# A change to a kernel

A Trainium2 kernel in raw Bass. Each change is traced through the code before it is run; then its result is given, and at the end why.

## The inputs

From the reference program:

~~~python
kernel_name = 'mk_decoder_postln_d1_seqx_r8_56c187'
~~~

The reference program's inputs, by name, type and shape:

~~~text
x: float32 [16, 128, 128]
ctx_1024: float32 [16, 128, 128]
L0_attn_W_Q: float32 [16, 64, 128]
L0_attn_b_Q: float32 [16, 64]
L0_attn_W_K: float32 [16, 64, 128]
L0_attn_b_K: float32 [16, 64]
L0_attn_W_V: float32 [16, 64, 128]
L0_attn_b_V: float32 [16, 64]
L0_attn_W_O: float32 [16, 128, 64]
L0_attn_b_O: float32 [128]
L0_xattn_Wq: float32 [1024, 128]
L0_xattn_bq: float32 [1024]
L0_xattn_Wk: float32 [1024, 128]
L0_xattn_bk: float32 [1024]
L0_xattn_Wv: float32 [1024, 128]
L0_xattn_bv: float32 [1024]
L0_xattn_Wo: float32 [128, 1024]
L0_xattn_bo: float32 [128]
L0_ffn_routing_token: float32 [128]
L0_ffn_light_gamma: float32 [128]
L0_ffn_light_w1: float32 [128, 64]
L0_ffn_light_b1: float32 [64]
L0_ffn_light_w2: float32 [64, 128]
L0_ffn_light_b2: float32 [128]
L0_ffn_heavy_gamma: float32 [128]
L0_ffn_heavy_w1: float32 [128, 512]
L0_ffn_heavy_b1: float32 [512]
L0_ffn_heavy_w2: float32 [512, 128]
L0_ffn_heavy_b2: float32 [128]
~~~

## The kernel

This version passes the check below. Parts that the changes do not touch are left out, as marked.

~~~python
from contextlib import ExitStack
import concourse.bass as bass
from concourse import mybir
B, T, D = 16, 128, 128
H, DH = 16, 64
HD = H * DH
NC = HD // 128
HALF = T // 2
IH, J, K = 2, 4, 8
FH, FL = 512, 64
NF = FH // 128 + 1
GB = 4
BANK = 512
EPS = 1e-5
NG = B // GB
def build(nc, x_nat, x_t, ctx_t, w_qk, w_v, w_o, b_qk, b_v, b_o,
          w2_q, w2_k, w2_v, w2_o, b2_q, b2_k, b2_v, b2_o,
          w_up, g_light, g_heavy, w_down, w_down_light, b_up, bd_light, bd_heavy,
          ident_in, perm_in, mask_in, out):
    fp32 = mybir.dt.float32
    fp32r = mybir.dt.float32r
    ALU = mybir.AluOpType
    ACT = mybir.ActivationFunctionType
    AX = mybir.AxisListType
    ctx = ExitStack()
    with ctx:
        def sb(name, shape, dtype=fp32):
            return ctx.enter_context(nc.sbuf_tensor(name, shape, dtype))
        def sem(name):
            return ctx.enter_context(nc.semaphore(name))
# ... lines 31 to 36 left out
        wo2 = sb("wo2", [128, K * D])
# ... lines 38 to 48 left out
        bdl_row = sb("bdl_row", [128, D])
        bdh_row = sb("bdh_row", [128, D])
        gam = sb("gam", [128, 2])
        ident = sb("ident", [128, 128])
        perm = sb("perm", [128, 128])
        mask = sb("mask", [128, K])
        minus_half = sb("minus_half", [128, 4])
        eps = sb("eps", [128, 4])
        xg, xg_hi, xg_lo = sb("xg", [128, GB * T]), sb("xg_hi", [128, GB * T], fp32r), sb("xg_lo", [128, GB * T], fp32r)
        cg, cg_hi, cg_lo = sb("cg", [128, GB * T]), sb("cg_hi", [128, GB * T], fp32r), sb("cg_lo", [128, GB * T], fp32r)
        xres = [sb(f"xres{i}", [T, D]) for i in range(2)]
        qt = sb("qt", [128, NC * GB * T])
        kt = sb("kt", [128, NC * GB * T])
# ... lines 62 to 66 left out
        pt = sb("pt", [T, H * T])
        ot = sb("ot", [128, NC * T])
        t1 = sb("t1", [T, D])
        st1 = sb("st1", [T, 6])
        mv1 = sb("mv1", [T, 2])
        ve1 = sb("ve1", [T, 1])
        rs1 = sb("rs1", [T, 1])
        x1 = sb("x1", [T, D])
        x1b = [sb(f"x1b{i}", [T, D]) for i in range(2)]
        x1t = sb("x1t", [128, T])
        qb = sb("qb", [128, HALF * 2 * H])
        kt2 = sb("kt2", [128, GB * H * HALF])
        v2s = sb("v2s", [T, HD])
        v2 = sb("v2", [128, J * 2 * IH * DH])
        s2 = sb("s2", [128, IH * K * H])
        mx2 = sb("mx2", [128, IH * K])
        sum2 = sb("sum2", [128, IH * K])
        inv2 = sb("inv2", [128, IH * K])
        pb = sb("pb", [128, IH * J * 2 * K * H])
        ot2 = sb("ot2", [128, K * H * 8])
        t2 = sb("t2", [T, D])
        st2 = sb("st2", [T, 6])
        mv2 = sb("mv2", [T, 2])
        ve2 = sb("ve2", [T, 1])
        rs2 = sb("rs2", [T, 1])
        x2 = sb("x2", [T, D])
        sq = sb("sq", [T, D])
        ss = sb("ss", [T, 1])
        ssm = sb("ssm", [T, 1])
        rn = sb("rn", [T, 1])
        xn = sb("xn", [T, D])
        x2b = sb("x2b", [T, B * D])
        xnt = sb("xnt", [128, B * T])
        ht = [qt[:, c * GB * T:(c + 1) * GB * T] for c in range(NF)]
        t3 = sb("t3", [T, GB * D])
        st3 = sb("st3", [T, GB * 6])
        mv3 = sb("mv3", [T, GB * 2])
        ve3 = sb("ve3", [T, GB])
        rs3 = sb("rs3", [T, GB])
        wqk, wv, wk2, wv2 = pb, pt, ot2, v2
        ps = ctx.enter_context(nc.psum_tensor("ps", [128, 8 * BANK], fp32))
        def bank(n, cols=BANK, banks=1):
            return ps[:, n * BANK:n * BANK + (banks - 1) * BANK + cols]
        T_BANK = [7, 0, 1, 6]
        V_BANK = [7, 0]
        PV_BANK = [1, 6]
        S_BANK = [7, 0, 1, 6]
        V2, O, PT2, X1T, PV2, Q2, O2, S2 = [2, 3], 4, 5, 2, [3, 4], [5, 2], 3, 4
        BLOCK_BANKS = {"A": [3, 4, 5, 2], "B": [2, 3, 4, 5], "C": [2, 3, 4, 5], "D": [2, 3, 4, 5],
                       "E": [2, 3, 4, 5], "F": [2, 3, 4, 5]}
        def dve_count(group, blk, r):
            return 8 * group + 2 * "ABCD".index(blk) + r + 1
        def k2_dve_count(group, blk, r):
            return 4 * group + 2 * "EF".index(blk) + r + 1
        def k2_act_count(group, blk, r):
            return 4 * group + 2 * "EF".index(blk) + r - 1
        def k2_half(c, h2, pp, kt2, src):
            return (kt2[64 * pp:64 * pp + 64, :].rearrange("p (b g t) -> p b g t", b=GB, g=H)[:, :, 2 * c + h2, :],
                    src.rearrange("p (b e t) -> p b e t", b=GB, e=2)[64 * h2:64 * h2 + 64, :, pp, :])
        def ot2_half(ih):
            return (ot2[:].rearrange("p (k h e) -> p k h e", k=K, h=H)[:, :, :, ih * J:(ih + 1) * J].rearrange("p k h j -> p j k h"),
                    bank(PV2[ih]).rearrange("p (j k h) -> p j k h", j=J, k=K))
        def act_count(group, blk, r):
            return 8 * group + 2 * "ABCD".index(blk) + r - 1
        H_BANK, X2T_BANK, Y_BANK = [0, 1], 6, 7
        in_xres = [sem(f"in_xres{i}") for i in range(2)]
# ... lines 133 to 140 left out
        in_perm = sem("in_perm")
        in_wk2 = sem("in_wk2")
        in_wq2 = sem("in_wq2")
        in_bqk2 = sem("in_bqk2")
        in_wv2 = sem("in_wv2")
        in_bv2 = sem("in_bv2")
        in_mask = sem("in_mask")
        in_wo2 = sem("in_wo2")
        in_bo2 = sem("in_bo2")
        in_ffn = sem("in_ffn")
        v2_moved = sem("v2_moved")
        out_stored = sem("out_stored")
        x_hi, x_lo, c_hi, c_lo, w_hi, w_lo = (sem(n) for n in ("x_hi", "x_lo", "c_hi", "c_lo", "w_hi", "w_lo"))
# ... lines 154 to 163 left out
        q2_ready, v2s_ready, s2_ready = (sem(n) for n in ("q2_ready", "v2s_ready", "s2_ready"))
        mx2_ready, sub2_ready, exp2_ready, sum2_ready, inv2_ready, p2_ready = (
            sem(n) for n in ("mx2_ready", "sub2_ready", "exp2_ready", "sum2_ready", "inv2_ready", "p2_ready"))
        pb_ready, ot2_by_act, ot2_by_dve = sem("pb_ready"), sem("ot2_by_act"), sem("ot2_by_dve")
        sum2x_ready, stats2_ready, mv2_ready, ve2_ready, rs2_ready = (
            sem(n) for n in ("sum2x_ready", "stats2_ready", "mv2_ready", "ve2_ready", "rs2_ready"))
        x2_ready, ss_ready, ssm_ready, rn_ready, xn_ready, xnt_ready, x2b_ready = (
            sem(n) for n in ("x2_ready", "ss_ready", "ssm_ready", "rn_ready", "xn_ready", "xnt_ready", "x2b_ready"))
        zeroed, half_set, bq_scaled, wup_scaled, bd_summed = (sem(n) for n in ("zeroed", "half_set", "bq_scaled", "wup_scaled", "bd_summed"))
        ht_ready, y_read, stats3_ready, mv3_ready, ve3_ready, rs3_ready, out_ready = (
            sem(n) for n in ("ht_ready", "y_read", "stats3_ready", "mv3_ready", "ve3_ready", "rs3_ready", "out_ready"))
        block = ctx.enter_context(nc.Block())
        FIRST_LOOPED, LAST_LOOPED, LAST = 3, 14, B + 1
        def run_steps(eng, step):
            for s in range(FIRST_LOOPED):
                step(s, s // 2, s // GB, s % GB, s < B, 1 <= s <= B, s >= 2)
            with eng.Fori(0, (LAST_LOOPED + 1 - FIRST_LOOPED) // GB) as i:
                for n in range(FIRST_LOOPED, FIRST_LOOPED + GB):
                    step(GB * i + n, GB // 2 * i + n // 2, i + n // GB, n % GB, True, True, True)
            for s in range(LAST_LOOPED + 1, LAST):
                step(s, s // 2, s // GB, s % GB, s < B, 1 <= s <= B, s >= 2)
        SPLITS = ([(wqk, wqk_hi, wqk_lo, u, in_wqk[u]) for u in range(4)] + [(wv, wv_hi, wv_lo, u, in_wv) for u in range(2)] +
# ... lines 186 to 188 left out
        def _(sp):
            sp.dma_start(xg[:], x_t[0]).then_inc(in_xg, 16)
            for u in range(4):
                sp.dma_start(wqk[:, u * BANK:(u + 1) * BANK], w_qk[:, u * BANK:(u + 1) * BANK]).then_inc(in_wqk[u], 16)
            sp.dma_start(wv[:, 0:HD], w_v).then_inc(in_wv, 16)
            sp.dma_start(cg[:], ctx_t[0]).then_inc(in_cg, 16)
            for tile, src, s_in in ((wk2[:], w2_k, in_wk2), (bk2[:], b2_k, in_bqk2), (bq2[:], b2_q, in_bqk2),
                                    (ident[:], ident_in, in_ident), (wv2[:], w2_v, in_wv2), (bv[:], b_v, in_bv),
                                    (wo[:], w_o, in_wo), (perm[:], perm_in, in_perm), (wq2[:], w2_q, in_wq2),
                                    (xres[1][:], x_nat[1], in_xres[1]), (mask[:], mask_in, in_mask), (wo2[:], w2_o, in_wo2)):
                sp.dma_start(tile, src).then_inc(s_in, 16)
            def step(s, h, g, phase, a, bc, d):
                b_par = 1 - phase % 2
                if phase == 3 and not isinstance(s, int):
                    sp.wait_ge(x_lo, g + 1)
                    sp.dma_start(xg[:], x_t[bass.ds(g + 1, 1)].rearrange("g p t -> p (g t)")).then_inc(in_xg, 16)
                    sp.wait_ge(c_lo, g + 1)
                    sp.dma_start(cg[:], ctx_t[bass.ds(g + 1, 1)].rearrange("g p t -> p (g t)")).then_inc(in_cg, 16)
                if a and bc and not (isinstance(s, int) and s == B - 1):
                    sp.wait_ge(sum1_ready, s)
                    sp.dma_start(xres[b_par][:], x_nat[bass.ds(s + 1, 1)].rearrange("b p t -> p (b t)")).then_inc(in_xres[b_par], 16)
                if bc:
                    if d:
                        sp.wait_ge(mm_pv2, 2 * s - 2)
                    else:
                        sp.wait_ge(v2s_ready, 2 * s)
                    for j in range(J):
                        for pp in range(2):
                            for ih in range(IH):
                                first = pp * HALF + ih * K * J + j
                                col = ((j * 2 + pp) * IH + ih) * DH
                                sp.dma_start(v2[:, col:col + DH],
                                             v2s[first:first + (K - 1) * J + 1:J, :].rearrange("k (g d) -> k g d", g=H)
                                             ).then_inc(v2_moved, 16)
            run_steps(sp, step)
            with sp.Fori(0, B // GB) as g:
                sp.wait_ge(out_ready, g + 1)
                sp.dma_start(out[bass.ds(g * GB, GB)].rearrange("b t d -> t b d"),
                             x2b[:, bass.ds(g * (GB * D), GB * D)].rearrange("t (b d) -> t b d", b=GB)
                             ).then_inc(out_stored, 16)
            sp.wait_ge(out_stored, 16 * (B // GB))
        @block.gpsimd
        def _(pool):
            nc.gpsimd.memset(minus_half[:], -0.5).then_inc(half_set, 1)
            nc.gpsimd.memset(eps[:], EPS).then_inc(half_set, 1)
            nc.gpsimd.memset(qb[:], 0.0).then_inc(zeroed, 1)
            pool.dma_start(bo_row[:], b_o.partition_broadcast(128)).then_inc(in_bo, 16)
            pool.dma_start(bo2_row[:], b2_o.partition_broadcast(128)).then_inc(in_bo2, 16)
            pool.dma_start(bv2_row[:], b2_v.partition_broadcast(128)).then_inc(in_bv2, 16)
            for tile, src in ((bdl_row[:], bd_light.partition_broadcast(128)), (bdh_row[:], bd_heavy.partition_broadcast(128)),
                              (gam[:, 0:1], g_light), (gam[:, 1:2], g_heavy), (wup[:], w_up),
                              (wdn[:], w_down), (wdl[:], w_down_light), (bup[:], b_up)):
                pool.dma_start(tile, src).then_inc(in_ffn, 16)
            pool.wait_ge(in_bo, 16)
            pool.wait_ge(in_ffn, 8 * 16)
            nc.gpsimd.tensor_tensor(bdl_row[:], bdl_row[:], bdh_row[:], ALU.add).then_inc(bd_summed, 1)
            pool.wait_ge(bd_summed, 1)
            pool.wait_ge(half_set, 2)
            pool.wait_ge(in_bo2, 16)
            s2v = s2[:].rearrange("p (i g) -> p i g", g=H)
            def softmax2(s):
                pool.wait_ge(mx2_ready, s - 1)
                nc.gpsimd.tensor_tensor(s2v, s2v, mx2[:].unsqueeze(2).to_broadcast([128, IH * K, H]),
                                        ALU.subtract).then_inc(sub2_ready, 1)
                pool.wait_ge(inv2_ready, s - 1)
                nc.gpsimd.tensor_tensor(s2v, s2v, inv2[:].unsqueeze(2).to_broadcast([128, IH * K, H]),
                                        ALU.mult).then_inc(p2_ready, 1)
            def rstd2(s):
                pool.wait_ge(mv2_ready, s - 1)
                nc.gpsimd.tensor_tensor(ve2[:], mv2[:, 1:2], eps[:, 0:1], ALU.add).then_inc(ve2_ready, 1)
                pool.wait_ge(ve2_ready, s - 1)
                nc.gpsimd.tensor_tensor(rs2[:], ve2[:], minus_half[:, 0:1], ALU.pow).then_inc(rs2_ready, 1)
            def rms2(s):
                pool.wait_ge(ssm_ready, s - 1)
                nc.gpsimd.tensor_tensor(rn[:], ssm[:], minus_half[:, 0:1], ALU.pow).then_inc(rn_ready, 1)
                nc.gpsimd.tensor_tensor(x2b[:, bass.ds((s - 2) * D, D)], x2[:], bdl_row[:], ALU.add).then_inc(x2b_ready, 1)
            def step(s, h, g, phase, a, bc, d):
                par, b_par = phase % 2, 1 - phase % 2
                if a:
                    pool.wait_ge(in_xres[par], 16 * (h + 1))
                    nc.gpsimd.tensor_tensor(xres[par][:], xres[par][:], bo_row[:], ALU.add).then_inc(xres_ready, 1)
                if d:
                    softmax2(s)
                if bc:
                    pool.wait_ge(mv1_ready, s)
                    nc.gpsimd.tensor_tensor(ve1[:], mv1[:, 1:2], eps[:, 0:1], ALU.add).then_inc(ve1_ready, 1)
                    pool.wait_ge(ve1_ready, s)
                    nc.gpsimd.tensor_tensor(rs1[:], ve1[:], minus_half[:, 0:1], ALU.pow).then_inc(rs1_ready, 1)
                    pool.wait_ge(x1_ready, s)
                    nc.gpsimd.tensor_tensor(x1b[b_par][:], x1[:], bo2_row[:], ALU.add).then_inc(x1b_ready, 1)
                for half in range(2):
                    if a:
                        pool.wait_ge(inv_ready, 2 * s + half + 1)
                        ph = p[:, half * 8 * T:(half + 1) * 8 * T].rearrange("q (h k) -> q h k", h=8)
                        nc.gpsimd.tensor_tensor(ph, ph, row_inv[:, 8 * half:8 * half + 8].unsqueeze(2).to_broadcast([T, 8, T]),
                                                ALU.mult).then_inc(p_ready, 1)
                if d:
                    rstd2(s)
                    rms2(s)
# ... lines 288 to 299 left out
        def _(act):
            act.dma_start(bqk[:], b_qk).then_inc(in_bqk, 16)
            act.dma_start(xres[0][:], x_nat[0]).then_inc(in_xres[0], 16)
            def split_hi(n):
                tile, hi, _, u, loaded = SPLITS[n]
                act.wait_ge(loaded, 16)
                nc.scalar.activation(hi[:, u * BANK:(u + 1) * BANK], tile[:, u * BANK:(u + 1) * BANK], ACT.Copy).then_inc(w_hi, 1)
            def x_high(group):
                act.wait_ge(in_xg, 16 * group + 16)
                nc.scalar.activation(xg_hi[:], xg[:], ACT.Copy).then_inc(x_hi, 1)
            def c_high(group):
                act.wait_ge(in_cg, 16 * group + 16)
                nc.scalar.activation(cg_hi[:], cg[:], ACT.Copy).then_inc(c_hi, 1)
            def qk_out(group, blk):
                for r in (2, 3):
                    u = 4 * "ABCD".index(blk) + r
                    dst = (qt if u < NC else kt)[:, (u % NC) * GB * T:(u % NC + 1) * GB * T]
                    act.wait_ge(mm_qk, 16 * group + u + 1)
                    nc.scalar.activation(dst, bank(BLOCK_BANKS[blk][r]), ACT.Identity, bias=bqk[:, u:u + 1],
                                         scale=DH ** -0.5 if u < NC else 1.0).then_inc(qk_by_act, 1)
            def k2_out(group, blk):
                for r in (2, 3):
                    c = 4 * "EF".index(blk) + r
                    act.wait_ge(mm_k2, 8 * group + c + 1)
                    for h2 in range(2):
                        for pp in range(2):
                            dst, src = k2_half(c, h2, pp, kt2, bank(BLOCK_BANKS[blk][r]))
                            last = nc.scalar.activation(dst, src, ACT.Identity, bias=bk2[64 * h2:64 * h2 + 64, c:c + 1])
                    last.then_inc(k2_by_act, 1)
            def exp2(s):
                act.wait_ge(sub2_ready, s - 1)
                nc.scalar.activation(s2[:], s2[:], ACT.Exp, scale=DH ** -0.5).then_inc(exp2_ready, 1)
            def regrouped(s):
                act.wait_ge(mm_pv2, 2 * (s - 2) + 1)
                dst, src = ot2_half(0)
                nc.scalar.activation(dst, src, ACT.Copy).then_inc(ot2_by_act, 1)
            def normed_x2(s):
                act.wait_ge(rn_ready, s - 1)
                nc.scalar.activation(xn[:], x2[:], ACT.Copy, scale=rn[:, 0:1]).then_inc(xn_ready, 1)
            def x2_transposed(s, where):
                act.wait_ge(mm_x2t, s - 1)
                nc.scalar.activation(xnt[:, bass.ds((s - 2) * T, T)], bank(where, T), ACT.Copy).then_inc(xnt_ready, 1)
            def step(s, h, g, phase, a, bc, d):
                par, b_par = phase % 2, 1 - phase % 2
                def transposed(u):
                    act.wait_ge(mm_t, 4 * s - 4 + u + 1)
                    nc.scalar.activation(pt[:, u * BANK:(u + 1) * BANK], bank(T_BANK[u]), ACT.Copy).then_inc(pt_ready, 1)
                def exponentials(q):
                    act.wait_ge(max_ready, 4 * s + q + 1)
                    for pos in range(4):
                        hd = 8 * (q // 2) + 2 * pos + q % 2
                        last = nc.scalar.activation(p[:, hd * T:(hd + 1) * T], bank(S_BANK[q])[:, pos * T:(pos + 1) * T], ACT.Exp,
                                                    bias=neg_max[:, hd:hd + 1], accum_out=row_sum[:, hd:hd + 1])
                    last.then_inc(exp_ready, 1)
# ... lines 354 to 400 left out
                if phase == 3 and not static:
                    act.wait_ge(mm_v, 2 * s + 2)
                    x_high(g + 1)
                if d:
# ... lines 405 to 412 left out
                    split_hi(9)
                if phase == 3 and not static:
                    qk_out(g + 1, "B")
                if phase == 0 and a:
                    if static and s == 0:
                        act.wait_ge(in_bqk2, 32)
                    k2_out(g, "E")
            run_steps(act, step)
            act.wait_ge(in_ffn, 8 * 16)
            for g in range(B // GB):
                for c in range(NF):
                    if (g, c) == (0, 0):
                        exp2(LAST)
# ... lines 426 to 434 left out
                    m = 128 if c < NF - 1 else FL
                    act.wait_ge(mm_h, NF * g + c + 1)
                    nc.scalar.activation(ht[c][0:m, :], bank(H_BANK[(NF * g + c) % 2])[0:m, :], ACT.Gelu,
                                         bias=bup[0:m, c:c + 1]).then_inc(ht_ready, 1)
        @block.vector
        def _(dve):
# ... lines 441 to 444 left out
            def split_lo(n):
                tile, hi, lo, u, _ = SPLITS[n]
                cols = slice(u * BANK, (u + 1) * BANK)
                dve.wait_ge(w_hi, n + 1)
                nc.vector.tensor_tensor(lo[:, cols], tile[:, cols], hi[:, cols].bitcast(fp32), ALU.subtract).then_inc(w_lo, 1)
            def x_low(group):
                dve.wait_ge(x_hi, group + 1)
                nc.vector.tensor_tensor(xg_lo[:], xg[:], xg_hi[:].bitcast(fp32), ALU.subtract).then_inc(x_lo, 1)
            def c_low(group):
                dve.wait_ge(c_hi, group + 1)
                nc.vector.tensor_tensor(cg_lo[:], cg[:], cg_hi[:].bitcast(fp32), ALU.subtract).then_inc(c_lo, 1)
            def qk_out(group, blk):
                for r in (0, 1):
                    u = 4 * "ABCD".index(blk) + r
                    dst = (qt if u < NC else kt)[:, (u % NC) * GB * T:(u % NC + 1) * GB * T]
                    dve.wait_ge(mm_qk, 16 * group + u + 1)
                    nc.vector.tensor_scalar(dst, bank(BLOCK_BANKS[blk][r]), DH ** -0.5 if u < NC else 1.0, bqk[:, u:u + 1],
                                            ALU.mult, ALU.add).then_inc(qk_by_dve, 1)
            def k2_out(group, blk):
                for r in (0, 1):
                    c = 4 * "EF".index(blk) + r
                    dve.wait_ge(mm_k2, 8 * group + c + 1)
                    for h2 in range(2):
                        for pp in range(2):
                            dst, src = k2_half(c, h2, pp, kt2, bank(BLOCK_BANKS[blk][r]))
                            last = nc.vector.tensor_scalar(dst, src, bk2[64 * h2:64 * h2 + 64, c:c + 1], None, ALU.add)
                    last.then_inc(k2_by_dve, 1)
            def regrouped(s):
                dve.wait_ge(mm_pv2, 2 * (s - 2) + 2)
                dst, src = ot2_half(1)
                nc.vector.tensor_copy(dst, src).then_inc(ot2_by_dve, 1)
            def max2(s):
                dve.wait_ge(s2_ready, s - 1)
                nc.vector.reduce_max(mx2[:], s2v, AX.X).then_inc(mx2_ready, 1)
            def sums2(s):
                dve.wait_ge(exp2_ready, s - 1)
                nc.vector.reduce_sum(sum2[:], s2v, AX.X).then_inc(sum2_ready, 1)
                dve.wait_ge(sum2_ready, s - 1)
                nc.vector.reciprocal(inv2[:], sum2[:]).then_inc(inv2_ready, 1)
            def block_diagonal(s, ih):
                dve.wait_ge(mm_pt2, s - 1)
                o = pb[:, ih * 1024:(ih + 1) * 1024].rearrange("p (q k h) -> p q k h", q=2 * J, k=K)
                i = bank(PT2)[:, ih * 128:(ih + 1) * 128].rearrange("p (q h) -> p q h", h=H)
                nc.vector.tensor_tensor(o, i.unsqueeze(2).to_broadcast([128, 2 * J, K, H]),
                                        mask[:].unsqueeze(1).unsqueeze(3).to_broadcast([128, 2 * J, K, H]),
                                        ALU.mult).then_inc(pb_ready, 1)
            def stats2(s, par):
                dve.wait_ge(mm_o2, s - 1)
                dve.wait_ge(x1b_ready, s - 1)
                nc.vector.tensor_tensor(t2[:], bank(O2, D), x1b[par][:], ALU.add).then_inc(sum2x_ready, 1)
                dve.wait_ge(sum2x_ready, s - 1)
                nc.vector.bn_stats(st2[:], t2[:]).then_inc(stats2_ready, 1)
                dve.wait_ge(bq_scaled, 1)
                dve.wait_ge(stats2_ready, s - 1)
                nc.vector.bn_aggr(mv2[:], st2[:]).then_inc(mv2_ready, 1)
            def x2_out(s):
                dve.wait_ge(rs2_ready, s - 1)
                nc.vector.tensor_scalar(x2[:], t2[:], mv2[:, 0:1], rs2[:, 0:1], ALU.subtract, ALU.mult).then_inc(x2_ready, 1)
                dve.wait_ge(x2_ready, s - 1)
                nc.vector.tensor_tensor_reduce(out=sq[:], in0=x2[:], in1=x2[:], scale=1.0, scalar=0.0,
                                               op0=ALU.mult, op1=ALU.add, accum_out=ss[:, 0:1]).then_inc(ss_ready, 1)
                dve.wait_ge(ss_ready, s - 1)
                nc.vector.tensor_scalar(ssm[:], ss[:], 1e-24, None, ALU.max).then_inc(ssm_ready, 1)
            def step(s, h, g, phase, a, bc, d):
                par, b_par = phase % 2, 1 - phase % 2
                static = isinstance(s, int)
                def q2_out(u):
                    dve.wait_ge(mm_q2, 2 * s - 2 + u + 1)
                    src = bank(Q2[u]).rearrange("p (c e t) -> p c e t", c=4, e=2)
                    for h2 in range(2):
                        rows = slice(64 * h2, 64 * h2 + 64)
                        for pp in range(2):
                            o = qb[64 * pp:64 * pp + 64, :].rearrange("p (t e h) -> p t e h", e=2, h=H)[:, :, pp, 8 * u + h2:8 * u + 8:2]
                            last = nc.vector.tensor_tensor(o, src[rows, :, pp, :].rearrange("p c t -> p t c"),
                                                           bq2[rows, 4 * u:4 * u + 4].unsqueeze(1).to_broadcast([64, HALF, 4]), ALU.add)
                    last.then_inc(q2_ready, 1)
                def score_max(q):
                    first = 8 * (q // 2) + q % 2
                    dve.wait_ge(mm_s, 4 * s + q + 1)
                    nc.vector.reduce_max(neg_max[:, first:first + 7:2], bank(S_BANK[q]).rearrange("p (h k) -> p h k", h=4),
                                         AX.X, negate=True).then_inc(max_ready, 1)
                if static and s == 0:
                    x_low(0)
# ... lines 528 to 579 left out
                if bc:
                    dve.wait_ge(rs1_ready, s)
                    nc.vector.tensor_scalar(x1[:], t1[:], mv1[:, 0:1], rs1[:, 0:1], ALU.subtract, ALU.mult).then_inc(x1_ready, 1)
                if a:
                    score_max(1)
# ... lines 585 to 589 left out
                if phase == 3 and not static:
                    x_low(g + 1)
                if phase == 0 and a and bc:
                    c_low(g)
                if bc:
                    if static and s == 1:
                        dve.wait_ge(zeroed, 1)
                        dve.wait_ge(in_bqk2, 32)
                    q2_out(0)
                if d:
                    regrouped(s)
                if a:
                    dve.wait_ge(exp_ready, 4 * s + 2)
                    nc.vector.reciprocal(row_inv[:, 0:8], row_sum[:, 0:8]).then_inc(inv_ready, 1)
# ... lines 604 to 610 left out
                if d:
                    stats2(s, par)
                if d:
                    x2_out(s)
                if bc:
                    dve.wait_ge(mm_s2, s)
                    sp2 = bank(S2, BANK, 2).rearrange("p (i g j) -> p i g j", g=H, j=J)
                    for j in range(J):
                        last = nc.vector.tensor_copy(s2[32 * j:32 * j + 32, :].rearrange("p (i g) -> p i g", g=H),
                                                    sp2[32 * j:32 * j + 32, :, :, j])
                    last.then_inc(s2_ready, 1)
                if static and s == 0:
                    split_lo(8)
                    split_lo(9)
                    dve.wait_ge(in_bqk2, 32)
                if phase == 0 and a:
                    k2_out(g, "E")
                if phase == 3 and not static:
                    qk_out(g + 1, "B")
                if static and s == 1:
                    dve.wait_ge(in_ffn, 8 * 16)
                    nc.vector.tensor_scalar(wup[:, 0:FH], wup[:, 0:FH], gam[:, 1:2], D ** 0.5, ALU.mult, ALU.mult).then_inc(wup_scaled, 1)
                    nc.vector.tensor_scalar(wup[:, FH:FH + FL], wup[:, FH:FH + FL], gam[:, 0:1], D ** 0.5, ALU.mult, ALU.mult).then_inc(wup_scaled, 1)
            run_steps(dve, step)
            def norm3(g):
                t3v = t3[:].rearrange("p (b d) -> p b d", b=GB)
                dve.wait_ge(x2b_ready, GB * (g + 1))
                dve.wait_ge(mm_y, g + 1)
                if g:
                    dve.wait_ge(out_ready, g)
                nc.vector.tensor_tensor(t3[:], bank(Y_BANK), x2b[:, g * (GB * D):(g + 1) * (GB * D)], ALU.add).then_inc(y_read, 1)
                dve.wait_ge(y_read, g + 1)
                for bb in range(GB):
                    last = nc.vector.bn_stats(st3[:, 6 * bb:6 * bb + 6], t3v[:, bb, :])
                last.then_inc(stats3_ready, 1)
                dve.wait_ge(stats3_ready, g + 1)
                for bb in range(GB):
                    last = nc.vector.bn_aggr(mv3[:, 2 * bb:2 * bb + 2], st3[:, 6 * bb:6 * bb + 6])
                last.then_inc(mv3_ready, 1)
                dve.wait_ge(rs3_ready, g + 1)
                for bb in range(GB):
                    col = (g * GB + bb) * D
                    last = nc.vector.tensor_scalar(x2b[:, col:col + D], t3v[:, bb, :], mv3[:, 2 * bb:2 * bb + 1],
                                                   rs3[:, bb:bb + 1], ALU.subtract, ALU.mult)
                last.then_inc(out_ready, 1)
# ... lines 656 to 667 left out
        def _(pe):
            def product3(out_cols, w_hi_cols, w_lo_cols, m_hi, m_lo):
                nc.tensor.matmul(out_cols, w_hi_cols, m_hi, start=True, stop=False)
                nc.tensor.matmul(out_cols, w_hi_cols, m_lo, start=False, stop=False)
                return nc.tensor.matmul(out_cols, w_lo_cols, m_hi, start=False, stop=True)
            def project_qk(group, blk, before):
                for r in range(4):
                    u = 4 * "ABCD".index(blk) + r
                    before(r)
                    cols = slice(u * 128, (u + 1) * 128)
                    product3(bank(BLOCK_BANKS[blk][r]), wqk_hi[:, cols], wqk_lo[:, cols], xg_hi[:], xg_lo[:]).then_inc(mm_qk, 1)
            def project_k2(group, blk, before):
                for r in range(4):
                    c = 4 * "EF".index(blk) + r
                    before(r)
                    cols = slice(c * 128, (c + 1) * 128)
                    product3(bank(BLOCK_BANKS[blk][r]), wk2_hi[:, cols], wk2_lo[:, cols], cg_hi[:], cg_lo[:]).then_inc(mm_k2, 1)
            def transpose_p2(s):
                pe.wait_ge(p2_ready, s - 1)
                for ih in range(IH):
                    last = nc.tensor.transpose(bank(PT2)[:, ih * 128:(ih + 1) * 128], s2[:, ih * 128:(ih + 1) * 128], ident[:])
                last.then_inc(mm_pt2, 1)
            def weighted_v2(s, ih):
                pe.wait_ge(pb_ready, 2 * (s - 2) + ih + 1)
                for q in range(2 * J):
                    pp = q % 2
                    last = nc.tensor.matmul(bank(PV2[ih])[64 * pp:64 * pp + 64, (q // 2) * 128:(q // 2 + 1) * 128],
                                            v2[:, (q * IH + ih) * DH:(q * IH + ih + 1) * DH],
                                            pb[:, (ih * 2 * J + q) * 128:(ih * 2 * J + q + 1) * 128], start=True, stop=True)
                last.then_inc(mm_pv2, 1)
            def project_o2(s):
                pe.wait_ge(ot2_by_act, s - 1)
                pe.wait_ge(ot2_by_dve, s - 1)
                for k in range(K):
                    last = nc.tensor.matmul(bank(O2, D), ot2[:, k * 128:(k + 1) * 128], wo2[:, k * D:(k + 1) * D],
                                            start=k == 0, stop=k == K - 1)
                last.then_inc(mm_o2, 1)
            def transpose_x2(s, where):
                pe.wait_ge(xn_ready, s - 1)
                nc.tensor.transpose(bank(where, T), xn[:], ident[:]).then_inc(mm_x2t, 1)
            def step(s, h, g, phase, a, bc, d):
                par, b_par = phase % 2, 1 - phase % 2
                static = isinstance(s, int)
                late = not static or s > 2
                def read(r, before):
                    group, blk = before
                    if r < 2:
                        pe.wait_ge(qk_by_dve, dve_count(group, blk, r))
                    else:
                        pe.wait_ge(qk_by_act, act_count(group, blk, r))
                def read_k2(r, blk):
                    if r < 2:
                        pe.wait_ge(k2_by_dve, k2_dve_count(g, blk, r))
                    else:
                        pe.wait_ge(k2_by_act, k2_act_count(g, blk, r))
                def ring_wait(r):
                    if phase == 0 and a:
                        read(r, (g, "D"))
                    elif phase == 1 and a:
                        read_k2(r, "F")
                    elif r == 1 and late:
                        pe.wait_ge(sum2x_ready, s - 2)
                    elif r == 2:
                        pe.wait_ge(s2_ready, s - 1)
                def transpose_p(u):
                    if u % 2 == 0:
                        pe.wait_ge(p_ready, 2 * s - 2 + u // 2 + 1)
                    for i in range(4):
                        hd = 4 * u + i
                        last = nc.tensor.transpose(bank(T_BANK[u])[:, i * T:(i + 1) * T], p[:, hd * T:(hd + 1) * T], ident[:])
                    last.then_inc(mm_t, 1)
# ... lines 739 to 829 left out
                def project_q2(u):
                    for c in range(4):
                        last = nc.tensor.matmul(bank(Q2[u])[:, c * T:(c + 1) * T],
                                                wq2[:, (4 * u + c) * 128:(4 * u + c + 1) * 128], x1t[:], start=True, stop=True)
                    last.then_inc(mm_q2, 1)
# ... lines 835 to 855 left out
                if d:
                    pe.wait_ge(in_wo2, 16)
                    project_o2(s)
                if phase == 3 and not static:
                    read(1, (g + 1, "A"))
                    read(2, (g + 1, "A"))
                if bc:
                    pe.wait_ge(sum1_ready, s)
                    pe.wait_ge(q2_ready, 2 * s)
                    if phase == 1:
                        read_k2(1, "F")
                        read_k2(3, "F")
                    for i in range(IH * K):
                        last = nc.tensor.matmul(bank(S2, BANK, 2)[:, i * H * J:(i + 1) * H * J],
                                                qb[:, i * 128:(i + 1) * 128],
                                                kt2[:].rearrange("p (b g t) -> p b g t", b=GB, g=H)[:, (phase - 1) % GB, :, J * i:J * i + J], start=True, stop=True)
                    last.then_inc(mm_s2, 1)
                if phase == 3 and not static:
                    def before_b(r):
                        if r == 0:
                            read(3, (g + 1, "A"))
                        elif r == 1:
                            pe.wait_ge(sum2x_ready, s - 1)
                        else:
                            pe.wait_ge(s2_ready, s)
                    project_qk(g + 1, "B", before_b)
                if phase == 0 and a:
# ... lines 883 to 885 left out
                    def before_e(r):
                        if static and s == 0:
                            read(r, (0, "D"))
                        elif r == 1:
                            pe.wait_ge(sum2x_ready, s - 1)
                        elif r >= 2:
                            pe.wait_ge(s2_ready, s)
                    project_k2(g, "E", before_e)
            run_steps(pe, step)
            def up(g, c):
                m = 128 if c < NF - 1 else FL
                nc.tensor.matmul(bank(H_BANK[(NF * g + c) % 2])[0:m, :], wup[:, c * 128:c * 128 + m],
                                 xnt[:, g * (GB * T):(g + 1) * (GB * T)], start=True, stop=True).then_inc(mm_h, 1)
# ... lines 899 to 930 left out
def kernel(x, ctx_1024, L0_attn_W_Q, L0_attn_b_Q, L0_attn_W_K, L0_attn_b_K, L0_attn_W_V, L0_attn_b_V, L0_attn_W_O,
# ... lines 932 to 935 left out
    import concourse.bacc as bacc
    from concourse.bass_utils import run_bass_kernel_spmd
    def a(z):
        return np.ascontiguousarray(np.asarray(z))
    def chunks(z):
        return a(np.asarray(z).reshape(-1, 128).T)
    order = np.arange(T).reshape(IH, J, 2, K).transpose(2, 0, 3, 1).reshape(-1)
    perm = np.zeros((T, T), np.float32)
    perm[order, np.arange(T)] = 1.0
    mask = np.zeros((128, K), np.float32)
    mask[np.arange(128), np.arange(128) // H] = 1.0
    x = np.asarray(x)
    c = np.asarray(ctx_1024)
    b_up = np.zeros((128, NF), np.float32)
    b_up[:, 0:NF - 1] = np.asarray(L0_ffn_heavy_b1).reshape(NF - 1, 128).T
    b_up[0:FL, NF - 1] = np.asarray(L0_ffn_light_b1)
    arrays = {
        "x_nat": a(x),
# ... lines 954 to 974 left out
        "b_up": b_up,
        "bd_light": a(L0_ffn_light_b2),
        "bd_heavy": a(L0_ffn_heavy_b2),
        "ident_in": np.eye(128, dtype=np.float32),
        "perm_in": perm,
        "mask_in": mask,
    }
    nc = bacc.Bacc("TRN2", target_bir_lowering=False, num_devices=1)
    args = {n: nc.dram_tensor(n, z.shape, mybir.dt.from_np(z.dtype), kind="ExternalInput").ap() for n, z in arrays.items()}
    out = nc.dram_tensor("out", (B, T, D), mybir.dt.float32, kind="ExternalOutput").ap()
    build(nc, out=out, **args)
    r = run_bass_kernel_spmd(nc, [arrays], core_ids=[0])
    return r.results[0]["out"]
~~~

## The check

Each version is built for the chip and then run in the instruction-level simulator with its race detector on. The run must end, and the outputs must be finite and agree with the reference within bounds. A version can fail by a data race, a semaphore race, a deadlock, NaN or inf, wrong values, a read of memory that it has not written, or a refusal by the build. The simulator fills memory that was never written with NaN and refuses most reads of bytes that still belong to an earlier tile. The race detector takes semaphore waits and drains, with what follows from them, as order. Queue order serves between TensorE's matmuls and transposes, except in the row-tile case below; on another engine it does not order a compute instruction's write after an earlier compute instruction's read, whatever the distance. It also counts as data races, when nothing orders them, two engines on one PSUM bank and 32-partition quadrant, reads included; two matmuls from different row tiles of one tiling mode into one bank and quadrant; and two Pool instructions in which different Q7 cores both read or both write the same 16 partitions, the cores being counted from each operand's start partition. A wait on an engine's compute instruction covers its earlier compute instructions. Most reads of SBUF or PSUM bytes last written under another tensor's name are refused, padding included.

## Change 1, to the kernel above

~~~diff
--- before.py
+++ after.py
@@ -16,7 +16,7 @@
 def build(nc, x_nat, x_t, ctx_t, w_qk, w_v, w_o, b_qk, b_v, b_o,
           w2_q, w2_k, w2_v, w2_o, b2_q, b2_k, b2_v, b2_o,
           w_up, g_light, g_heavy, w_down, w_down_light, b_up, bd_light, bd_heavy,
-          ident_in, perm_in, mask_in, out):
+          ident_in, perm_in, mask_in, own_j_in, out):
     fp32 = mybir.dt.float32
     fp32r = mybir.dt.float32r
     ALU = mybir.AluOpType
@@ -52,6 +52,7 @@
         ident = sb("ident", [128, 128])
         perm = sb("perm", [128, 128])
         mask = sb("mask", [128, K])
+        own_j = sb("own_j", [128, J])
         minus_half = sb("minus_half", [128, 4])
         eps = sb("eps", [128, 4])
         xg, xg_hi, xg_lo = sb("xg", [128, GB * T]), sb("xg_hi", [128, GB * T], fp32r), sb("xg_lo", [128, GB * T], fp32r)
@@ -74,16 +75,16 @@
         x1 = sb("x1", [T, D])
         x1b = [sb(f"x1b{i}", [T, D]) for i in range(2)]
         x1t = sb("x1t", [128, T])
-        qb = sb("qb", [128, HALF * 2 * H])
-        kt2 = sb("kt2", [128, GB * H * HALF])
+        qt2 = sb("qt2", [128, HALF * H])
+        kb = sb("kb", [128, GB * HALF * 2 * H])
         v2s = sb("v2s", [T, HD])
         v2 = sb("v2", [128, J * 2 * IH * DH])
         s2 = sb("s2", [128, IH * K * H])
         mx2 = sb("mx2", [128, IH * K])
         sum2 = sb("sum2", [128, IH * K])
         inv2 = sb("inv2", [128, IH * K])
-        pb = sb("pb", [128, IH * J * 2 * K * H])
-        ot2 = sb("ot2", [128, K * H * 8])
+        pb = pt
+        ot2 = ot
         t2 = sb("t2", [T, D])
         st2 = sb("st2", [T, 6])
         mv2 = sb("mv2", [T, 2])
@@ -98,12 +99,12 @@
         x2b = sb("x2b", [T, B * D])
         xnt = sb("xnt", [128, B * T])
         ht = [qt[:, c * GB * T:(c + 1) * GB * T] for c in range(NF)]
-        t3 = sb("t3", [T, GB * D])
+        t3 = kt[:, 0:GB * D]
         st3 = sb("st3", [T, GB * 6])
         mv3 = sb("mv3", [T, GB * 2])
         ve3 = sb("ve3", [T, GB])
         rs3 = sb("rs3", [T, GB])
-        wqk, wv, wk2, wv2 = pb, pt, ot2, v2
+        wqk, wv, wk2, wv2 = pt, p, ot, v2
         ps = ctx.enter_context(nc.psum_tensor("ps", [128, 8 * BANK], fp32))
         def bank(n, cols=BANK, banks=1):
             return ps[:, n * BANK:n * BANK + (banks - 1) * BANK + cols]
@@ -120,9 +121,9 @@
             return 4 * group + 2 * "EF".index(blk) + r + 1
         def k2_act_count(group, blk, r):
             return 4 * group + 2 * "EF".index(blk) + r - 1
-        def k2_half(c, h2, pp, kt2, src):
-            return (kt2[64 * pp:64 * pp + 64, :].rearrange("p (b g t) -> p b g t", b=GB, g=H)[:, :, 2 * c + h2, :],
-                    src.rearrange("p (b e t) -> p b e t", b=GB, e=2)[64 * h2:64 * h2 + 64, :, pp, :])
+        def k2_half(c, h2, ih, src):
+            return (kb[64 * ih:64 * ih + 64, :].rearrange("p (b t e g) -> p b t e g", b=GB, e=2, g=H)[:, :, :, ih, 2 * c + h2],
+                    src.rearrange("p (b e t) -> p b e t", b=GB, e=2)[64 * h2:64 * h2 + 64, :, ih, :])
         def ot2_half(ih):
             return (ot2[:].rearrange("p (k h e) -> p k h e", k=K, h=H)[:, :, :, ih * J:(ih + 1) * J].rearrange("p k h j -> p j k h"),
                     bank(PV2[ih]).rearrange("p (j k h) -> p j k h", j=J, k=K))
@@ -144,7 +145,7 @@
         in_bqk2 = sem("in_bqk2")
         in_wv2 = sem("in_wv2")
         in_bv2 = sem("in_bv2")
-        in_mask = sem("in_mask")
+        in_mask, in_own_j = sem("in_mask"), sem("in_own_j")
         in_wo2 = sem("in_wo2")
         in_bo2 = sem("in_bo2")
         in_ffn = sem("in_ffn")
@@ -169,7 +170,7 @@
             sem(n) for n in ("sum2x_ready", "stats2_ready", "mv2_ready", "ve2_ready", "rs2_ready"))
         x2_ready, ss_ready, ssm_ready, rn_ready, xn_ready, xnt_ready, x2b_ready = (
             sem(n) for n in ("x2_ready", "ss_ready", "ssm_ready", "rn_ready", "xn_ready", "xnt_ready", "x2b_ready"))
-        zeroed, half_set, bq_scaled, wup_scaled, bd_summed = (sem(n) for n in ("zeroed", "half_set", "bq_scaled", "wup_scaled", "bd_summed"))
+        own_picked, zeroed, half_set, bq_scaled, wup_scaled, bd_summed = (sem(n) for n in ("own_picked", "zeroed", "half_set", "bq_scaled", "wup_scaled", "bd_summed"))
         ht_ready, y_read, stats3_ready, mv3_ready, ve3_ready, rs3_ready, out_ready = (
             sem(n) for n in ("ht_ready", "y_read", "stats3_ready", "mv3_ready", "ve3_ready", "rs3_ready", "out_ready"))
         block = ctx.enter_context(nc.Block())
@@ -195,7 +196,7 @@
             for tile, src, s_in in ((wk2[:], w2_k, in_wk2), (bk2[:], b2_k, in_bqk2), (bq2[:], b2_q, in_bqk2),
                                     (ident[:], ident_in, in_ident), (wv2[:], w2_v, in_wv2), (bv[:], b_v, in_bv),
                                     (wo[:], w_o, in_wo), (perm[:], perm_in, in_perm), (wq2[:], w2_q, in_wq2),
-                                    (xres[1][:], x_nat[1], in_xres[1]), (mask[:], mask_in, in_mask), (wo2[:], w2_o, in_wo2)):
+                                    (xres[1][:], x_nat[1], in_xres[1]), (own_j[:], own_j_in, in_own_j), (mask[:], mask_in, in_mask), (wo2[:], w2_o, in_wo2)):
                 sp.dma_start(tile, src).then_inc(s_in, 16)
             def step(s, h, g, phase, a, bc, d):
                 b_par = 1 - phase % 2
@@ -212,13 +213,13 @@
                         sp.wait_ge(mm_pv2, 2 * s - 2)
                     else:
                         sp.wait_ge(v2s_ready, 2 * s)
-                    for j in range(J):
-                        for pp in range(2):
+                    for pp in range(2):
+                        for j in range(J):
                             for ih in range(IH):
-                                first = pp * HALF + ih * K * J + j
-                                col = ((j * 2 + pp) * IH + ih) * DH
+                                first = (ih * K * 2 + pp) * J + j
+                                col = ((pp * J + j) * IH + ih) * DH
                                 sp.dma_start(v2[:, col:col + DH],
-                                             v2s[first:first + (K - 1) * J + 1:J, :].rearrange("k (g d) -> k g d", g=H)
+                                             v2s[first:first + (K - 1) * 2 * J + 1:2 * J, :].rearrange("k (g d) -> k g d", g=H)
                                              ).then_inc(v2_moved, 16)
             run_steps(sp, step)
             with sp.Fori(0, B // GB) as g:
@@ -231,7 +232,7 @@
         def _(pool):
             nc.gpsimd.memset(minus_half[:], -0.5).then_inc(half_set, 1)
             nc.gpsimd.memset(eps[:], EPS).then_inc(half_set, 1)
-            nc.gpsimd.memset(qb[:], 0.0).then_inc(zeroed, 1)
+            nc.gpsimd.memset(kb[:], 0.0).then_inc(zeroed, 1)
             pool.dma_start(bo_row[:], b_o.partition_broadcast(128)).then_inc(in_bo, 16)
             pool.dma_start(bo2_row[:], b2_o.partition_broadcast(128)).then_inc(in_bo2, 16)
             pool.dma_start(bv2_row[:], b2_v.partition_broadcast(128)).then_inc(in_bv2, 16)
@@ -322,8 +323,8 @@
                     c = 4 * "EF".index(blk) + r
                     act.wait_ge(mm_k2, 8 * group + c + 1)
                     for h2 in range(2):
-                        for pp in range(2):
-                            dst, src = k2_half(c, h2, pp, kt2, bank(BLOCK_BANKS[blk][r]))
+                        for ih in range(IH):
+                            dst, src = k2_half(c, h2, ih, bank(BLOCK_BANKS[blk][r]))
                             last = nc.scalar.activation(dst, src, ACT.Identity, bias=bk2[64 * h2:64 * h2 + 64, c:c + 1])
                     last.then_inc(k2_by_act, 1)
             def exp2(s):
@@ -416,6 +417,7 @@
                 if phase == 0 and a:
                     if static and s == 0:
                         act.wait_ge(in_bqk2, 32)
+                        act.wait_ge(zeroed, 1)
                     k2_out(g, "E")
             run_steps(act, step)
             act.wait_ge(in_ffn, 8 * 16)
@@ -465,8 +467,8 @@
                     c = 4 * "EF".index(blk) + r
                     dve.wait_ge(mm_k2, 8 * group + c + 1)
                     for h2 in range(2):
-                        for pp in range(2):
-                            dst, src = k2_half(c, h2, pp, kt2, bank(BLOCK_BANKS[blk][r]))
+                        for ih in range(IH):
+                            dst, src = k2_half(c, h2, ih, bank(BLOCK_BANKS[blk][r]))
                             last = nc.vector.tensor_scalar(dst, src, bk2[64 * h2:64 * h2 + 64, c:c + 1], None, ALU.add)
                     last.then_inc(k2_by_dve, 1)
             def regrouped(s):
@@ -513,9 +515,9 @@
                     src = bank(Q2[u]).rearrange("p (c e t) -> p c e t", c=4, e=2)
                     for h2 in range(2):
                         rows = slice(64 * h2, 64 * h2 + 64)
-                        for pp in range(2):
-                            o = qb[64 * pp:64 * pp + 64, :].rearrange("p (t e h) -> p t e h", e=2, h=H)[:, :, pp, 8 * u + h2:8 * u + 8:2]
-                            last = nc.vector.tensor_tensor(o, src[rows, :, pp, :].rearrange("p c t -> p t c"),
+                        for ih in range(IH):
+                            o = qt2[64 * ih:64 * ih + 64, :].rearrange("p (t h) -> p t h", h=H)[:, :, 8 * u + h2:8 * u + 8:2]
+                            last = nc.vector.tensor_tensor(o, src[rows, :, ih, :].rearrange("p c t -> p t c"),
                                                            bq2[rows, 4 * u:4 * u + 4].unsqueeze(1).to_broadcast([64, HALF, 4]), ALU.add)
                     last.then_inc(q2_ready, 1)
                 def score_max(q):
@@ -593,8 +595,7 @@
                     c_low(g)
                 if bc:
                     if static and s == 1:
-                        dve.wait_ge(zeroed, 1)
-                        dve.wait_ge(in_bqk2, 32)
+                        dve.wait_ge(in_own_j, 16)
                     q2_out(0)
                 if d:
                     regrouped(s)
@@ -614,15 +615,18 @@
                     x2_out(s)
                 if bc:
                     dve.wait_ge(mm_s2, s)
-                    sp2 = bank(S2, BANK, 2).rearrange("p (i g j) -> p i g j", g=H, j=J)
-                    for j in range(J):
-                        last = nc.vector.tensor_copy(s2[32 * j:32 * j + 32, :].rearrange("p (i g) -> p i g", g=H),
-                                                    sp2[32 * j:32 * j + 32, :, :, j])
-                    last.then_inc(s2_ready, 1)
+                    scores = bank(S2, BANK, 2).rearrange("p (k j e g) -> p k j e g", k=K, j=J, e=IH)
+                    own = s2[:].rearrange("p (e k g) -> p k e g", e=IH, k=K)
+                    nc.vector.tensor_scalar(own, scores[:, :, 0], own_j[:, 0:1], None, ALU.mult).then_inc(own_picked, 1)
+                    for j in range(1, J):
+                        dve.wait_ge(own_picked, (J - 1) * s - (J - 1) + j)
+                        nc.vector.scalar_tensor_tensor(out=own, in0=scores[:, :, j], scalar=own_j[:, j:j + 1], in1=own,
+                                                       op0=ALU.mult, op1=ALU.add).then_inc(own_picked if j < J - 1 else s2_ready, 1)
                 if static and s == 0:
                     split_lo(8)
                     split_lo(9)
                     dve.wait_ge(in_bqk2, 32)
+                    dve.wait_ge(zeroed, 1)
                 if phase == 0 and a:
                     k2_out(g, "E")
                 if phase == 3 and not static:
@@ -633,12 +637,12 @@
                     nc.vector.tensor_scalar(wup[:, FH:FH + FL], wup[:, FH:FH + FL], gam[:, 0:1], D ** 0.5, ALU.mult, ALU.mult).then_inc(wup_scaled, 1)
             run_steps(dve, step)
             def norm3(g):
-                t3v = t3[:].rearrange("p (b d) -> p b d", b=GB)
+                t3v = t3.rearrange("p (b d) -> p b d", b=GB)
                 dve.wait_ge(x2b_ready, GB * (g + 1))
                 dve.wait_ge(mm_y, g + 1)
                 if g:
                     dve.wait_ge(out_ready, g)
-                nc.vector.tensor_tensor(t3[:], bank(Y_BANK), x2b[:, g * (GB * D):(g + 1) * (GB * D)], ALU.add).then_inc(y_read, 1)
+                nc.vector.tensor_tensor(t3, bank(Y_BANK), x2b[:, g * (GB * D):(g + 1) * (GB * D)], ALU.add).then_inc(y_read, 1)
                 dve.wait_ge(y_read, g + 1)
                 for bb in range(GB):
                     last = nc.vector.bn_stats(st3[:, 6 * bb:6 * bb + 6], t3v[:, bb, :])
@@ -689,9 +693,10 @@
                 last.then_inc(mm_pt2, 1)
             def weighted_v2(s, ih):
                 pe.wait_ge(pb_ready, 2 * (s - 2) + ih + 1)
-                for q in range(2 * J):
-                    pp = q % 2
-                    last = nc.tensor.matmul(bank(PV2[ih])[64 * pp:64 * pp + 64, (q // 2) * 128:(q // 2 + 1) * 128],
+                for n in range(2 * J):
+                    j, pp = n // 2, n % 2
+                    q = pp * J + j
+                    last = nc.tensor.matmul(bank(PV2[ih])[64 * pp:64 * pp + 64, j * 128:(j + 1) * 128],
                                             v2[:, (q * IH + ih) * DH:(q * IH + ih + 1) * DH],
                                             pb[:, (ih * 2 * J + q) * 128:(ih * 2 * J + q + 1) * 128], start=True, stop=True)
                 last.then_inc(mm_pv2, 1)
@@ -865,10 +870,11 @@
                     if phase == 1:
                         read_k2(1, "F")
                         read_k2(3, "F")
-                    for i in range(IH * K):
-                        last = nc.tensor.matmul(bank(S2, BANK, 2)[:, i * H * J:(i + 1) * H * J],
-                                                qb[:, i * 128:(i + 1) * 128],
-                                                kt2[:].rearrange("p (b g t) -> p b g t", b=GB, g=H)[:, (phase - 1) % GB, :, J * i:J * i + J], start=True, stop=True)
+                    for i in range(K * 2):
+                        k, pp = i // 2, i % 2
+                        first = ((phase - 1) % GB * K * 2 + i) * 2 * J * H
+                        last = nc.tensor.matmul(bank(S2, BANK, 2)[64 * pp:64 * pp + 64, k * 128:(k + 1) * 128],
+                                                qt2[:, i * J * H:(i + 1) * J * H], kb[:, first:first + 128], start=True, stop=True)
                     last.then_inc(mm_s2, 1)
                 if phase == 3 and not static:
                     def before_b(r):
@@ -939,11 +945,13 @@
         return np.ascontiguousarray(np.asarray(z))
     def chunks(z):
         return a(np.asarray(z).reshape(-1, 128).T)
-    order = np.arange(T).reshape(IH, J, 2, K).transpose(2, 0, 3, 1).reshape(-1)
+    order = np.arange(T).reshape(IH, J, 2, K).transpose(0, 3, 2, 1).reshape(-1)
     perm = np.zeros((T, T), np.float32)
     perm[order, np.arange(T)] = 1.0
     mask = np.zeros((128, K), np.float32)
     mask[np.arange(128), np.arange(128) // H] = 1.0
+    own_j = np.zeros((128, J), np.float32)
+    own_j[np.arange(128), np.arange(128) // H % J] = 1.0
     x = np.asarray(x)
     c = np.asarray(ctx_1024)
     b_up = np.zeros((128, NF), np.float32)
@@ -978,6 +986,7 @@
         "ident_in": np.eye(128, dtype=np.float32),
         "perm_in": perm,
         "mask_in": mask,
+        "own_j_in": own_j,
     }
     nc = bacc.Bacc("TRN2", target_bir_lowering=False, num_devices=1)
     args = {n: nc.dram_tensor(n, z.shape, mybir.dt.from_np(z.dtype), kind="ExternalInput").ap() for n, z in arrays.items()}
~~~

### Trace

1. Hunks in order.
- `build` gains `own_j_in`; SBUF `own_j` [128, 4].
- `qb` [128, 2048] becomes `qt2` [128, 1024]; `kt2` [128, 4096] becomes `kb` [128, 8192].
- `pb = pt`, `ot2 = ot`, `t3 = kt[:, 0:512]`; `wqk, wv, wk2` move to `pt, p, ot`.
- `k2_half` scatters into `kb`; semaphores `in_own_j` and `own_picked` are added.
- SP loads `own_j`; the `v2` DMAs use new rows and columns.
- Pool zeroes `kb` in place of `qb`.
- ACT and DVE `k2_out` loop over `ih`; DVE's `zeroed` wait moves to step 0, and ACT gains one there.
- `q2_out` writes `qt2`; the step 1 DVE waits change.
- The score copy becomes one `tensor_scalar` and three `scalar_tensor_tensor`.
- `norm3` uses the view `t3`; `weighted_v2` renumbers `q`; the score matmuls go from 32 to 16.
- Host: `order`, `own_j`.

2. Space per partition. Removed: `pb` 8 KiB, `ot2` 4 KiB, `t3` 2 KiB, half of `qb` 4 KiB, in all 18 KiB. Added: 16 KiB for `kb` and 16 bytes. The total shrinks. The aliases fit: `pt` has 16*128 = 2048 columns for `pb` (2*4*2*8*16 = 2048) and `wqk` (4*512); `ot` has 8*128 = 1024 for `ot2` and `wk2`.

3. Token order. Token = ih*64 + j*16 + pp*8 + k. `transpose(0, 3, 2, 1)` places it at ih*64 + k*8 + pp*4 + j. The `v2` DMA starts at `(ih * K * 2 + pp) * J + j` = ih*64 + pp*4 + j and steps `2 * J` = 8 over k. Last source row: 64+4+3+56 = 127, in bounds. The indices agree. The host lines that build `ctx_t` are left out.

4. Scores. `kb` columns are (b, t, e, g), and rows 64*ih receive only e = ih. For i = (k, pp), `first` = (b*16 + i)*128: with b = 3, i = 15 it is 8064, ending at 8192, exactly the width. The lhsT `qt2[:, i*64:(i+1)*64]` has columns (j, h), so output rows are 64*pp + 16*j + h, columns k*128 + (j', e, g). The zero blocks make column e use only the ih = e rows. That gives q(e,k,pp,j,h)·k(e,k,pp,j',g). `own_j` is 1 where partition//16 % 4 = j, so j' = j is selected. Values agree.

5. Does the rest of the second attention follow the new row order? `s2` is (pp, j, h) by (ih, k, g). Transposed, its columns are (q, h) with q = pp*4 + j; `weighted_v2` takes `q = pp * J + j` and `v2` column `(pp * J + j) * IH + ih`. Output column `j * 128` still feeds the (j k h) view of `ot2_half`. Consistent.

6. Are the score matmuls legal? Each contracts all 128 rows and writes 64 partitions at 0 or 64, 128 columns; k = 0..3 lie in bank 4, k = 4..7 in bank 5. They are different column tiles of one row tile. The Trainium skill's PSUM page says `first_mm` clears bits, not data, and each matmul here is a whole group, so nothing is lost. All 128 x 1024 cells are written before DVE reads them.

7. Can a NaN enter through 0 times an unselected score? `kb` is zeroed whole by Pool; ACT and DVE wait `zeroed` before the first `k2_out(g, "E")`, and F follows on the same engines. PE waits `read_k2(1, "F")` and `read_k2(3, "F")`, so all inputs are finite. Those waits also order PE after the memset.

8. `own_picked` counts. Per step it rises by 1 (the `tensor_scalar`) plus j = 1, 2: three. Waits are 3s-3+j: at s = 1 they are 1, 2, 3; at s = 9, 25, 26, 27; at s = 16, 46, 47, 48. Each is met exactly by the instruction before it, including the same-engine read after write, which the skill's Vector page says needs a semaphore. j = 3 increments `s2_ready`, once per step as before.

9. Operands of the new DVE instructions: one PSUM tensor input, `in1` and `out` the same SBUF pattern, scalar [128, 1], all from partition 0. Three free dimensions (8, 2, 16) resemble the mask product's. No quadrant mismatch arises. `own_j` is written by SP, and `dve.wait_ge(in_own_j, 16)` at s = 1 precedes its use.

10. Which waits went? `in_bqk2` at s = 1 is covered by the DVE wait on 32 in step 0. `zeroed` guarded `qb`; `qt2` is written in full (2 u, 2 h2, 2 ih), so needs none. Rewriting `qt2` in the next step follows DVE's `mm_s2` wait. Rewriting `kb` at phase 0: PE issues the S2 matmuls before `project_k2(g, "E", ...)`, and `k2_out` waits `mm_k2`, which covers them.

11. `pt` as `pb`. ACT `transposed` waits `mm_t` of step s, so every earlier PE instruction, `weighted_v2` of step s-1 included, is done; that PE read had waited `pb_ready`, ordering DVE's writes too. In the other direction `block_diagonal` waits only `mm_pt2`. That closes if `transpose_p2` stands after the PE reads of `pt`; the calls are partly left out in step.

12. `ot` as `ot2`. DVE's `regrouped(s)` stands after x1, which derives from the output projection that reads `ot`, so that read is done. For ACT, `regrouped` waits `mm_pv2`, with calls left out. Bank 4 serves both `O` and `PV2[1]`, and DVE evacuates PV2[1] after x1, so the second `weighted_v2` belongs after `O`; for ih = 0 the printed lines do not settle it. The next step's `ot` writes come after PV matmuls queued behind `project_o2`.

13. Initial weights. `wqk` in `pt` is split in step 0, and `pt` is first overwritten in step 1. `wk2` in `ot` is split before `project_k2` in step 0; `ot` is overwritten in step 1. `wv` in `p` is tighter: `exponentials` writes `p` already in step 0 after `max_ready`. DVE's splits 4 and 5 must precede the score maximum it waits on. Those calls are left out; no printed line shows the opposite. ACT's own reads in `split_hi` likewise depend on unseen placement.

14. `t3` in `kt`. `norm3` first waits `mm_y`, a PE product behind the last scores in PE order, so reads of `kt` are done, and its writers preceded those. The view is written in full before `bn_stats`.

15. Indices, counts and operands all close. The riskiest new access is DVE's `pb` write into `pt`, held by `dve.wait_ge(mm_pt2, s - 1)` together with PE order, and next the `wv` load in `p`. No printed line shows a fault, so the forecast is a pass, with remaining doubt about a race in the aliased buffers.

Verdict before the run: it passes the check (chance of passing: 73 in 100).

### Result

The version was refused by the build.

~~~text
AssertionError: scalar_tensor_tensor: in1 lowers to [[256, 128], [16, 8], [128, 2], [1, 16]], which has 3 free dimensions of more than one element; the compiler back end takes at most two besides the partition dimension (contiguous dimensions merge: slice or rearrange the operand so that they do, or issue one scalar_tensor_tensor per outer index) (the compiler back end: "ScalarTensorTensor instruction requires 2D or 3D inputs")
  line 441, in build: @block.vector
  line 638, in _: run_steps(dve, step)
  line 180, in run_steps: step(s, s // 2, s // GB, s % GB, s < B, 1 <= s <= B, s >= 2)
  line 623, in step: nc.vector.scalar_tensor_tensor(out=own, in0=scores[:, :, j], scalar=own_j[:, j:j + 1], in1=own,
~~~

## Trying a fix

The build refuses `in1` of the new `scalar_tensor_tensor`: beside the partition entry `[256, 128]` it has `[16, 8]`, `[128, 2]` and `[1, 16]`. They come from the change's line `own = s2[:].rearrange("p (e k g) -> p k e g", e=IH, k=K)`. In `s2` an e step is 8 * 16 = 128, a k step 16 and a g step 1, so with k before e nothing merges. In `scores[:, :, j]` e and g do merge, into 32, leaving two dimensions. Step 9 saw three dimensions and compared them to the mask product, a `tensor_tensor` without this limit in the message. A repair must give at most two. Fixing e does so: `own[:, :, e]` is 128 contiguous elements, and the scores keep k and g. Reordering `s2` would disturb softmax, transpose and `block_diagonal`. No other printed line issues a `scalar_tensor_tensor`.

~~~diff
--- before.py
+++ after.py
@@ -621,6 +621,8 @@
                     for j in range(1, J):
                         dve.wait_ge(own_picked, (J - 1) * s - (J - 1) + j)
-                        nc.vector.scalar_tensor_tensor(out=own, in0=scores[:, :, j], scalar=own_j[:, j:j + 1], in1=own,
-                                                       op0=ALU.mult, op1=ALU.add).then_inc(own_picked if j < J - 1 else s2_ready, 1)
+                        for e in range(IH):
+                            last = nc.vector.scalar_tensor_tensor(out=own[:, :, e, :], in0=scores[:, :, j, e, :], scalar=own_j[:, j:j + 1],
+                                                                  in1=own[:, :, e, :], op0=ALU.mult, op1=ALU.add)
+                        last.then_inc(own_picked if j < J - 1 else s2_ready, 1)
                 if static and s == 0:
                     split_lo(8)
~~~

Each instruction now covers one e: one merged free dimension in `in1` and `out`, two in `in0`. The two e halves touch disjoint columns, and only the second increments, which covers the first, so `own_picked` still rises by three per step and `s2_ready` by one. The `tensor_scalar` before it already built. No space is added. The main doubt is a fault the refusal hid, most likely a race in `pt`, `ot` or `p`, whose left-out uses no printed line settles. Chance of passing: 77 in 100.

The patched version passed the check.

The run confirms that the patch cures the refusal and that nothing else fails this check; it was not run on a chip. Nothing of the change is lost: each step issues six `scalar_tensor_tensor` for three, with the same waits. False in the cause is "Reordering `s2` would disturb softmax": the softmax works on groups of 16 in any order. `block_diagonal` reads bank `PT2` and `mask`, not `s2`, so the order reaches it only through `transpose_p2`.

## Why change 1 failed

The deciding rule comes from the message: besides the partition dimension, an operand of `scalar_tensor_tensor` may keep two dimensions after contiguous ones merge. Before the change the scores were moved by `tensor_copy`, one per j, and no printed line issued a `scalar_tensor_tensor`, so no printed instruction stood under this rule.

On a chip. The build refuses this version, so no program exists and nothing reaches a chip.

The trace in hindsight. Step 9 is false in "Three free dimensions (8, 2, 16) resemble the mask product's." It counted the dimensions correctly and then took a `tensor_tensor` as evidence for a `scalar_tensor_tensor`. The printed `rearrange` was enough to see that nothing merges; the limit itself stands in the message. Step 15's "Indices, counts and operands all close" falls with step 9. The recounts of space in step 2, of `kb` columns in step 4 and of `own_picked` in step 8 hold; in the patched version the count still rises by three per step. Step 1's "the score matmuls go from 32 to 16" is false as well: `range(IH * K)` and `range(K * 2)` are both 16, so only the shape of each matmul changes. This has no part in the refusal.

To carry over. When a change introduces a `scalar_tensor_tensor`, or gives one a new view, write out each operand's [step, count] list, merge what is contiguous, and hold the remainder against that instruction's own limit of two free dimensions. A `tensor_tensor` with three in the same kernel is no evidence for it.
